# Grouped-query causal attention block followed by a top-two mixture-of-experts feed-forward

A Trainium2 kernel in raw Bass, and a series of changes to it. Each change is traced through the code, then its result is given.

The kernel builds one instruction list per engine in `Queue` objects. `count` numbers the tokens that some later entry waits for, and `play` emits those waits and increments on one semaphore per engine, while each DMA raises a DMA semaphore by 16. The loop over `step` runs the attention as a software pipeline: front stages normalise a 128-row tile, project it, rotate it and split Q, K and V into bfloat16 parts, `pass1` finds score maxima, `pass2` and `weigh` form the softmax products, and back stages project, normalise and route. Banks 3, 4, 5 and 7 rotate through `place`, with `readers` naming the last reader of each bank. The second loop runs ten experts in chunks of split float32r matmuls, accumulates into `ACC` on the vector engine and stores the result.

## The inputs

The reference program's inputs, by name, type and shape:

~~~text
L0_attn_x: float32 [8, 256, 256]
L0_attn_Wq: float32 [256, 256]
L0_attn_Wk: float32 [256, 64]
L0_attn_Wv: float32 [256, 64]
L0_attn_Wo: float32 [256, 256]
L0_attn_b_out: float32 [256]
L0_ffn_w_router: float32 [8, 256]
L0_ffn_wg: float32 [8, 640, 256]
L0_ffn_wu: float32 [8, 640, 256]
L0_ffn_wd: float32 [8, 256, 640]
L0_ffn_sg: float32 [2, 640, 256]
L0_ffn_su: float32 [2, 640, 256]
L0_ffn_sd: float32 [2, 256, 640]
~~~

## The kernel

This version passes the check below.

~~~python
from contextlib import ExitStack
import concourse.bass as bass
from concourse import mybir
F32 = mybir.dt.float32
F32R = mybir.dt.float32r
BF16 = mybir.dt.bfloat16
F16 = mybir.dt.float16
ALU = mybir.AluOpType
ACT = mybir.ActivationFunctionType
AXX = mybir.AxisListType.X
P = 128
NB = 8
NT = 16
NG = 8
NE = 8
NX = 10
IC = 5
TG = 4
EPS = 1e-5
LEAD = 7
TB = 4
SCALE = 8 ** -0.5
class Token:
    def __init__(self, sem, value=None):
        self.sem, self.value, self.wanted = sem, value, False
class Queue:
    def __init__(self, sem):
        self.sem, self.items = sem, []
    def __call__(self, after, what):
        token = Token(self.sem)
        for t in after:
            if t is not None:
                t.wanted = True
        self.items.append((after, what, token))
        return token
    def dma(self, after, out, in_, sem, count):
        for t in after:
            if t is not None:
                t.wanted = True
        self.items.append((after, lambda e: e.dma_start(out, in_).then_inc(sem, 16), None))
        return Token(sem, 16 * count)
    def count(self):
        n = 0
        for _, _, token in self.items:
            if token is not None and token.wanted:
                n += 1
                token.value = n
    def play(self, eng):
        seen = {}
        for after, what, token in self.items:
            need = {}
            for t in after:
                if t is not None:
                    need[t.sem] = max(need.get(t.sem, 0), t.value)
            for sem, value in need.items():
                if seen.get(sem, 0) < value:
                    eng.wait_ge(sem, value)
                    seen[sem] = value
            if what is None:
                continue
            ins = what(eng)
            if token is not None and token.wanted:
                ins.then_inc(self.sem, 1)
def build(nc, x, wqkv, wo, bout, wr, wffn, rope, cf32, cbf, out):
    ctx = ExitStack()
    with ctx:
        def sem(name):
            return ctx.enter_context(nc.semaphore(name))
        def sb(name, shape, dt, stack=ctx):
            return stack.enter_context(nc.sbuf_tensor(name, shape, dt))
        pe, act, dve, pool, sp = (Queue(sem(n)) for n in ("s_pe", "s_act", "s_dve", "s_pool", "s_sp"))
        PS = ctx.enter_context(nc.psum_tensor("PS", [P, 4096], F32))
        def bank(b, lo=0, hi=512):
            return PS[:, 512 * b + lo:512 * b + hi]
        X1 = sb("X1", [P, NT, 256], F32)
        XH = sb("XH", [P, 2, NT * P], F32R)
        XL = sb("XL", [P, 2, NT * P], F32R)
        RAW = sb("RAW", [P, 3840], F32)
        BN = sb("BN", [P, 48, 6], F32)
        MV = sb("MV", [P, 48, 2], F32)
        VE = sb("VE", [P, 48], F32)
        RS = sb("RS", [P, 48], F32)
        mhalf = sb("mhalf", [P, 1], F32)
        CF = sb("CF", [P, 192], F32)
        identf = CF[:, 0:128]
        LT = CF[:, 128:192]
        ES = sb("ES", [P, NT, NE], F32)
        CMB = sb("CMB", [P, NT, NE], F32)
        CTX = sb("CTX", [P, 2, 2, 256], F32)
        CTT = sb("CTT", [P, 2, 256], F32)
        YY = sb("YY", [P, 2, 256], F32)
        BO = sb("BO", [P, 256], F32)
        WO = sb("WO", [P, 2, 256], F32)
        WRF = sb("WRF", [P, 16], F32)
        WRH = sb("WRH", [P, 16], F32R)
        WRL = sb("WRL", [P, 16], F32R)
        att = ExitStack()
        def ab(name, shape, dt):
            return sb(name, shape, dt, att)
        QT = ab("QT", [P, 3, 16, 256], BF16)
        KAB = ab("KAB", [P, 3, NG, 2, 256], BF16)
        QC = ab("QC", [P, 2, 32, 64], BF16)
        KC = ab("KC", [P, 2, NG, 2, 64], BF16)
        VP = ab("VP", [P, 4, 2, NG, 25], BF16)
        NMT = ab("NMT", [48, 2, 256], BF16)
        NM = ab("NM", [P, 2, 2, 16], F32)
        NR = ab("NR", [P, 2, 16], F32)
        NBF = ab("NBF", [P, 2, 48], BF16)
        PF = ab("PF", [P, 2, 1536], F32)
        PH = ab("PH", [P, 3, 1536], F16)
        PL = ab("PL", [P, 3, 1536], F16)
        WQ = ab("WQ", [P, 2, 384], F32)
        CB = ab("CB", [P, 3 * 128], BF16)
        ident = CB[:, 0:128]
        maskn = CB[:, 128:256]
        maskt = CB[:, 256:384]
        ROPE = ab("ROPE", [P, 2, 16], F32)
        XN = ab("XN", [P, 2, 256], F32)
        XNT = ab("XNT", [P, 2, 256], F32)
        RQ = ab("RQ", [P, 2, 384], F32)
        RA = ab("RA", [P, 320], F32)
        RB = ab("RB", [P, 320], F32)
        RR = ab("RR", [P, 320], F32)
        RT = ab("RT", [P, 320], F32)
        VR = ab("VR", [P, 64], F32)
        CS = ab("CS", [P, 128], F32)
        RC = ab("RC", [P, 16], F32)
        att.close()
        ACC = sb("ACC", [P, NT, 256], F32)
        WH = [sb(f"WH{n}", [P, 3840], F32R) for n in range(2)]
        WL = [sb(f"WL{n}", [P, 3840], F32R) for n in range(2)]
        SS = sb("SS", [P, 2, 512], F32)
        HF = sb("HF", [P, 2, 512], F32)
        HH = sb("HH", [P, 4, 512], F32R)
        HL = sb("HL", [P, 4, 512], F32R)
        RK = sb("RK", [P, 3, 1024], F32)
        SG = sb("SG", [P, 3, 128], F32)
        SM = sb("SM", [P, 2, 16], F32)
        def mm(after, o, l, r, start, stop=True):
            return pe(after, lambda e: e.matmul(o, l, r, start=start, stop=stop, skip_group_check=True))
        def tr(after, o, i, idn):
            return pe(after, lambda e: e.transpose(o, i, idn))
        def actv(after, o, i, func=ACT.Copy, scale=1.0):
            return act(after, lambda e: e.activation(o, i, func, scale=scale))
        def cp(after, o, i):
            return dve(after, lambda e: e.tensor_copy(o, i))
        def tt(after, o, a, b, op):
            return dve(after, lambda e: e.tensor_tensor(o, a, b, op))
        def ts(after, o, i, s1, s2, op0, op1):
            return dve(after, lambda e: e.tensor_scalar(o, i, s1, s2, op0, op1))
        def wide(mask, k):
            return mask.unsqueeze(1).broadcast_to([P, k, 128])
        d_x = [sp.dma([], X1[:, 2 * b:2 * b + 2, :],
                      x[256 * b:256 * b + 256, :].rearrange("(t p) d -> p t d", p=P), sem(f"d_x{b}"), 1)
               for b in range(1)]
        d_cf = sp.dma([], CF[:, :], cf32, sem("d_cf"), 1)
        d_wq = sp.dma([], WQ[:, :, :], wqkv.rearrange("(k p) n -> p k n", p=P), sem("d_wq"), 1)
        d_rp = sp.dma([], ROPE[:, :, :], rope, sem("d_rp"), 1)
        d_cb = sp.dma([], CB[:, :].bitcast(mybir.dt.uint16), cbf, sem("d_cb"), 1)
        d_x += [sp.dma([], X1[:, 2 * b:2 * b + 2, :],
                       x[256 * b:256 * b + 256, :].rearrange("(t p) d -> p t d", p=P), sem(f"d_x{b}"), 1)
                for b in range(1, NB)]
        d_wo = sp.dma([], WO[:, :, :], wo.rearrange("(k p) n -> p k n", p=P), sem("d_wo"), 1)
        d_bo = sp.dma([], BO[:, :], bout, sem("d_bo"), 1)
        d_wr = sp.dma([], WRF[:, :], wr, sem("d_wr"), 1)
        s_nm = [sem(f"d_nm{k}") for k in range(6)]
        s_raw = sem("d_raw")
        def load_expert(e, after):
            return sp.dma(after, RAW[:, :], wffn[e], s_raw, e + 1)
        raw = load_expert(0, [])
        z_mh = pool([], lambda e: e.memset(mhalf[:, :], -0.5))
        z_qc = pool([], lambda e: e.memset(QC[:, :, :, :], 0.0))
        z_kc = pool([], lambda e: e.memset(KC[:, :, :, :, :], 0.0))
        z_kab = pool([], lambda e: e.memset(KAB[:, :, :, :, :], 0.0))
        z_one = pool([z_kc], lambda e: e.memset(KC[:, :, :, :, 48:51], 1.0))
        z_vp = pool([], lambda e: e.memset(VP[:, :, :, :, :], 1.0))
        t_wrh = cp([d_wr], WRH[:, :], WRF[:, :])
        t_wrl = tt([t_wrh], WRL[:, :], WRF[:, :], WRH[:, :].bitcast(F32), ALU.subtract)
        def stats(after, src, i):
            a = dve(after, lambda e: e.bn_stats(BN[:, i, :], src))
            b = dve([a], lambda e: e.bn_aggr(MV[:, i, :], BN[:, i, :]))
            c = ts([b], VE[:, i:i + 1], MV[:, i, 1:2], EPS, None, ALU.add, ALU.bypass)
            return pool([c, z_mh], lambda e: e.tensor_tensor(RS[:, i:i + 1], VE[:, i:i + 1], mhalf[:, :], ALU.pow))
        def normed(after, o, src, i):
            return ts(after, o, src, MV[:, i, 0:1], RS[:, i:i + 1], ALU.subtract, ALU.mult)
        ring = [3, 4, 5, 7]
        readers = {b: [] for b in range(8)}
        turn = [0]
        def place():
            b = ring[turn[0] % len(ring)]
            turn[0] += 1
            return b
        st = {}
        def front_stats(i):
            st["xs", i] = stats([d_x[i // 2]], X1[:, i, :], i)
        def front_norm(i):
            st["xn", i] = normed([st["xs", i], st.get(("xnr", i - 2))], XN[:, i % 2, :], X1[:, i, :], i)
        def front_turn(i):
            c = place()
            for k in range(2):
                t = tr([st["xn", i], d_cf] + readers[c], bank(c, 128 * k, 128 * k + 128),
                       XN[:, i % 2, 128 * k:128 * k + 128], identf)
            st["xnr", i] = t
            e = actv([t, st.get(("qkv", i - 2))], XNT[:, i % 2, :], bank(c, 0, 256))
            readers[c] = [e]
            st["xnt", i] = e
        def front_qkv(i):
            c = place()
            for k in range(2):
                t = mm([st["xnt", i], d_wq] + readers[c], bank(c, 0, 384), XNT[:, i % 2, 128 * k:128 * k + 128],
                       WQ[:, k, :], k == 0, k == 1)
            st["qkv", i] = t
            e = actv([t, st.get(("rqr", i - 2))], RQ[:, i % 2, :], bank(c, 0, 384))
            readers[c] = [e]
            st["rq", i] = e
        def parts_of(i):
            T = i % 2
            r = RQ[:, T, :]
            return (T, r, VP[:, (i // 2) % 4, T, :, :], r[:, 320:384].rearrange("p (h d) -> p h d", d=8),
                    VR[:, :].rearrange("p (h d) -> p h d", d=8),
                    RR[:, :].rearrange("p (h d) -> p h d", d=8), RT[:, :].rearrange("p (h d) -> p h d", d=8),
                    QC[:, T, :, :].rearrange("p h (s d) -> p h s d", d=8),
                    KC[:, T, :, :, :].rearrange("p h u (s d) -> p h u s d", d=8)[:, :, 0, :, :])
        def front_rope(i):
            T, r, vb, v, vr, R, Rt, Q, K = parts_of(i)
            qk = r[:, 0:320].rearrange("p (h d) -> p h d", d=8)
            C = ROPE[:, T, 0:8].unsqueeze(1).broadcast_to([P, 40, 8])
            S = ROPE[:, T, 8:16].unsqueeze(1).broadcast_to([P, 40, 8])
            rb = RB[:, :].rearrange("p (h d) -> p h d", d=8)
            a1 = tt([st["rq", i], d_rp], RA[:, :].rearrange("p (h d) -> p h d", d=8), qk, C, ALU.mult)
            a2 = tt([], rb[:, :, 0:4], qk[:, :, 4:8], S[:, :, 0:4], ALU.mult)
            a3 = tt([], rb[:, :, 4:8], qk[:, :, 0:4], S[:, :, 4:8], ALU.mult)
            st["a3", i] = a3
            st["v1", i] = cp([st.get(("pv", i // 2 - 4)), z_vp], vb[:, :, 0:8], v)
        def front_first(i):
            T, r, vb, v, vr, R, Rt, Q, K = parts_of(i)
            a4 = tt([st["a3", i]], RR[:, :], RA[:, :], RB[:, :], ALU.add)
            st["v2", i] = tt([st["v1", i]], vr, v, vb[:, :, 0:8], ALU.subtract)
            st["q1", i] = cp([a4, z_qc, z_one, st.get(("qtr", i - 2))], Q[:, :, 0:3, :],
                             R[:, 0:32, :].unsqueeze(2).broadcast_to([P, 32, 3, 8]))
        def front_second(i):
            T, r, vb, v, vr, R, Rt, Q, K = parts_of(i)
            cp([st.get(("ktr", i - 2))], K[:, :, 0:4:3, :], R[:, 32:40, :].unsqueeze(2).broadcast_to([P, 8, 2, 8]))
            k1 = cp([], K[:, :, 5, :], R[:, 32:40, :])
            v3 = cp([st["v2", i]], vb[:, :, 8:16], vr)
            st["q2", i] = tt([st["q1", i]], Rt[:, 0:32, :], R[:, 0:32, :], Q[:, :, 0, :], ALU.subtract)
            st["k2", i] = tt([k1], Rt[:, 32:40, :], R[:, 32:40, :], K[:, :, 0, :], ALU.subtract)
            v4 = tt([v3], vb[:, :, 16:24], vr, vb[:, :, 8:16], ALU.subtract)
            st["rqr", i] = v4
            st["v", i] = v4
        def front_third(i):
            T, r, vb, v, vr, R, Rt, Q, K = parts_of(i)
            q3 = cp([st["q2", i]], Q[:, :, 3:5, :], Rt[:, 0:32, :].unsqueeze(2).broadcast_to([P, 32, 2, 8]))
            k3 = cp([st["k2", i]], K[:, :, 1:5:3, :], Rt[:, 32:40, :].unsqueeze(2).broadcast_to([P, 8, 2, 8]))
            st["q4", i] = tt([q3], Q[:, :, 5, :], Rt[:, 0:32, :], Q[:, :, 3, :], ALU.subtract)
            k4 = tt([k3], K[:, :, 2, :], Rt[:, 32:40, :], K[:, :, 1, :], ALU.subtract)
            st["k5", i] = cp([k4], KC[:, T, :, 1, :], KC[:, T, :, 0, :])
        def spread_q(i, m):
            b, T = i // 2, i % 2
            c = place()
            o = bank(c).bitcast(BF16)
            for n in range(8):
                p = 8 * m + n
                t = tr([st["q4", i], d_cb] + readers[c], o[:, 128 * n:128 * n + 128],
                       QC[:, T, 2 * p:2 * p + 2, :].rearrange("p h d -> p (h d)"), ident)
            if m == 1:
                st["qtr", i] = t
            e = actv([t, st.get(("p2", 8 * (b - 2) - 1))], QT[:, b % 3, 8 * m:8 * m + 8, 128 * T:128 * T + 128],
                     o.rearrange("p (n t) -> p n t", t=128))
            readers[c] = [e]
            st["qt", i] = e
        def spread_k(i):
            b, T = i // 2, i % 2
            c = place()
            o = bank(c).bitcast(BF16)
            for n in range(NG):
                t = tr([st["k5", i], d_cb] + readers[c], o[:, 128 * n:128 * n + 128],
                       KC[:, T, n, :, :].rearrange("p u d -> p (u d)"), ident)
            st["ktr", i] = t
            kv = o.rearrange("p (n t) -> p n t", t=128)
            old = st.get(("p2", 8 * (b - 2) - 1))
            actv([t, old, z_kab], KAB[0:64, b % 3, :, 0, 128 * T:128 * T + 128], kv[0:64])
            e = actv([], KAB[64:128, b % 3, :, 1, 128 * T:128 * T + 128], kv[64:128])
            readers[c] = [e]
            st["kt", i] = e
        def pass1(n):
            b, g = n // 8, n % 8
            u = b % 3
            h, q = n // 4 % 2, n % 4
            w = [st["qt", 2 * b + 1], st["kt", 2 * b + 1]]
            c = place()
            mm(w + readers[c], bank(c).rearrange("p (a t) -> p a t", a=4), ident, wide(maskn, 4), True, False)
            for j in range(2):
                t = mm([], bank(c, 256 * j, 256 * j + 256), QT[:, u, 2 * g + j, 0:128],
                       KAB[:, u, g, :, 0:128], False)
            readers[c] = [most([t, st.get(("nmr", n // 4 - 2))], NM[:, h, 0, 4 * q:4 * q + 4],
                               bank(c).rearrange("p (h t) -> p h t", t=128))]
            for j in range(2):
                c = place()
                o = bank(c).rearrange("p (a t) -> p a t", a=2)
                mm(readers[c], o[:, :, 128:256], ident, wide(maskn, 2), True, False)
                t = mm([], bank(c), QT[:, u, 2 * g + j, 128:256],
                       KAB[:, u, g, :, :].rearrange("p a t -> p (a t)"), False)
                r = most([t], NM[:, h, 1, 4 * q + 2 * j:4 * q + 2 * j + 2], o)
                readers[c] = [r]
            st["p1", n] = r
        def most(after, o, i):
            return dve(after, lambda e: e.tensor_reduce(o, i, AXX, ALU.max, negate=True))
        def neg_parts(m):
            src = NM[:, m % 2, :, :].rearrange("p t (i a) -> p t a i", a=2)
            nb = NBF[:, :, :].rearrange("p t (a s i) -> p t a s i", a=2, s=3)
            nr = NR[:, :, :].rearrange("p t (a i) -> p t a i", a=2)
            a = cp([st["p1", 4 * m + 3], st.get(("nbt", m - 1))], nb[:, :, :, 0, :], src)
            b = tt([a], nr, src, nb[:, :, :, 0, :], ALU.subtract)
            st["nmr", m] = b
            c = cp([b], nb[:, :, :, 1, :], nr)
            st["nb", m] = tt([c], nb[:, :, :, 2, :], nr, nb[:, :, :, 1, :], ALU.subtract)
        def neg_turn(m):
            c = place()
            o = bank(c, 0, 128).bitcast(BF16)
            for T in range(2):
                t = tr([st["nb", m]] + readers[c], o[0:48, 128 * T:128 * T + 128], NBF[:, T, :], ident)
            st["nbt", m] = t
            e = actv([t, st.get(("nmt", m - 2))], NMT[:, m % 2, :], o[0:48, :])
            readers[c] = [e]
            b, h = m // 2, m % 2
            for a in range(2):
                for s in range(3):
                    k = 3 * a + s
                    r = sp.dma([e, st.get(("p2", 4 * (m - 1)))],
                               QT[64 * a + 48 + s:64 * a + 49 + s, b % 3, 8 * h:8 * h + 8, :],
                               NMT[24 * a + 8 * s:24 * a + 8 * s + 8, m % 2, :], s_nm[k], m + 1)
                    st["row", m, k] = r
            st["nmt", m] = r
        def pass2(n):
            b, g = n // 8, n % 8
            u = b % 3
            w = readers[0] + [st["row", n // 4, k] for k in range(6)]
            for a in range(2):
                o = bank(a).rearrange("p (j t) -> p j t", j=2)
                mm(w, o[:, :, 0:128], ident, wide(maskt, 2), True, False)
                w = []
                mm([], o, KAB[:, u, g, a, 0:128], QT[:, u, 2 * g:2 * g + 2, :], False)
            o = bank(2).rearrange("p (a j t) -> p a j t", a=2, j=2)
            mm([], bank(2).rearrange("p (a t) -> p a t", a=4), ident, wide(maskt, 4), True, False)
            for a in range(2):
                t = mm([], o[:, a, :, :], KAB[:, u, g, a, 128:256], QT[:, u, 2 * g:2 * g + 2, 128:256], False)
            st["p2", n] = t
            pf, ph, pl = PF[:, n % 2, :], PH[:, n % 3, :], PL[:, n % 3, :]
            e = actv([t, st.get(("lo", n - 2)), st.get(("hi", n - 2))], pf, PS[:, 0:1536], ACT.Exp, SCALE)
            readers[0] = [e]
            st["e", n] = e
        def parts(n):
            pf, ph, pl = PF[:, n % 2, :], PH[:, n % 3, :], PL[:, n % 3, :]
            h = actv([st["e", n], st.get(("pvg", n - 3))], ph, pf)
            st["hi", n] = h
            st["lo", n] = pool([h], lambda e: e.tensor_tensor(pl, pf, ph, ALU.subtract))
        def weigh(n):
            b, g = n // 8, n % 8
            vp = VP[:, b % 4, :, g, :]
            w = [st["hi", n], st["lo", n], st["v", 2 * b], st["v", 2 * b + 1]]
            if g % 2 == 0:
                w.append(st.get(("flush", n - 1)))
            for h4 in range(4):
                j, a = h4 // 2, h4 % 2
                c = 512 * a + 256 * j
                d = 1024 + 256 * a + 128 * j
                for T in range(2):
                    o = bank(6, 200 * T + 100 * (g % 2) + 25 * h4, 200 * T + 100 * (g % 2) + 25 * h4 + 25)
                    blocks = [(c, 0)] if T == 0 else [(c + 128, 0), (d, 1)]
                    for m, (at, kb) in enumerate(blocks):
                        for part in (PH, PL):
                            t = mm(w, o, part[:, n % 3, at:at + 128], vp[:, kb, :],
                                   m == 0 and part is PH, m == len(blocks) - 1 and part is PL)
                            w = []
            st["pvg", n] = t
            if g == 7:
                st["pv", b] = t
            if g % 2 == 1:
                src = bank(6, 0, 400).rearrange("p (h k) -> p h k", k=25)
                cs = CS[:, :].rearrange("p (h d) -> p h d", d=8)
                r1 = dve([t, st.get(("flush", n - 2))],
                         lambda e: e.reciprocal(RC[:, :], src[:, :, 24]))
                r2 = dve([], lambda e: e.tensor_reduce(
                    cs, src[:, :, 0:24].rearrange("p h (s d) -> p h d s", d=8), AXX, ALU.add))
                q = g // 2
                r3 = tt([r2, st.get(("ctr", 2 * b - 3))],
                        CTX[:, b % 2, :, 64 * q:64 * q + 64].rearrange("p t (h d) -> p t h d", d=8),
                        CS[:, :].rearrange("p (t h d) -> p t h d", t=2, d=8),
                        RC[:, :].rearrange("p (t h) -> p t h", t=2).unsqueeze(3).broadcast_to([P, 2, 8, 8]),
                        ALU.mult)
                st["flush", n] = r3
        def back_turn(i):
            b, T = i // 2, i % 2
            c = place()
            for k in range(2):
                t = tr([st["flush", 8 * b + 7]] + readers[c], bank(c, 128 * k, 128 * k + 128),
                       CTX[:, b % 2, T, 128 * k:128 * k + 128], identf)
            st["ctr", i] = t
            e = actv([t, st.get(("wo", i - 2))], CTT[:, T, :], bank(c, 0, 256))
            readers[c] = [e]
            st["ctt", i] = e
        def back_out(i):
            T = i % 2
            c = place()
            for k in range(2):
                t = mm([st["ctt", i], d_wo] + readers[c], bank(c, 0, 256), CTT[:, T, 128 * k:128 * k + 128],
                       WO[:, k, :], k == 0, k == 1)
            st["wo", i] = t
            y = tt([t, d_bo, st.get(("x2t", i - 2))], YY[:, T, :], bank(c, 0, 256), BO[:, :], ALU.add)
            readers[c] = [y]
            st["ys", i] = stats([y], YY[:, T, :], 16 + i)
        def back_norm(i):
            T = i % 2
            n1 = normed([st["ys", i]], YY[:, T, :], YY[:, T, :], 16 + i)
            x1 = tt([n1], X1[:, i, :], X1[:, i, :], YY[:, T, :], ALU.add)
            st["x1", i] = x1
            st["x1s", i] = stats([x1], X1[:, i, :], 32 + i)
        def back_norm2(i):
            T = i % 2
            st["x2", i] = normed([st["x1s", i], st.get(("x2t", i - 2))], YY[:, T, :], X1[:, i, :], 32 + i)
        def back_turn2(i):
            T = i % 2
            c = place()
            for k in range(2):
                t = tr([st["x2", i]] + readers[c], bank(c, 128 * k, 128 * k + 128),
                       YY[:, T, 128 * k:128 * k + 128], identf)
            st["x2t", i] = t
            src = bank(c, 0, 256).rearrange("p (k t) -> p k t", k=2)
            h = actv([t], XH[:, :, 128 * i:128 * i + 128], src)
            l = tt([h], XL[:, :, 128 * i:128 * i + 128], src, XH[:, :, 128 * i:128 * i + 128].bitcast(F32),
                   ALU.subtract)
            readers[c] = [l]
            st["xl", i] = l
        def back_route(i):
            c = place()
            w = [st["xl", i], t_wrl] + readers[c]
            n = 0
            for k in range(2):
                for a, r in ((XH, WRH), (XH, WRL), (XL, WRH), (XL, WRL)):
                    t = mm(w if n == 0 else [], bank(c, 0, 8), a[:, k, 128 * i:128 * i + 128],
                           r[:, 8 * k:8 * k + 8], n == 0, n == 7)
                    n += 1
            e = actv([t], ES[:, i, :], bank(c, 0, 8), ACT.Exp, -1.0)
            readers[c] = [e]
            st["es", i] = e
        WD = {}
        def split_piece(e, m, after):
            c = slice(768 * m, 768 * m + 768)
            hi, lo = WH[e % 2], WL[e % 2]
            h = actv([raw] + after, hi[:, c], RAW[:, c])
            l = tt([h], lo[:, c], RAW[:, c], hi[:, c].bitcast(F32), ALU.subtract)
            WD[e, m] = l
            return l
        def spread_q0(i):
            spread_q(i, 0)
        def spread_q1(i):
            spread_q(i, 1)
        FRONT = [(front_stats, -25), (front_norm, -24), (front_turn, -22), (front_qkv, -21), (front_rope, -20), (front_first, -19), (front_second, -18), (front_third, -17), (spread_q0, -14), (spread_q1, -13), (spread_k, -12)]
        BACK = [(back_turn, 11), (back_out, 12), (back_norm, 14), (back_norm2, 15), (back_turn2, 17), (back_route, 18)]
        START = -8
        def step(n):
            if 0 <= n < 64:
                pass2(n)
            if 0 <= n + LEAD < 64:
                pass1(n + LEAD)
            if 0 <= n - 2 < 64:
                weigh(n - 2)
            if 0 <= n < 64:
                parts(n)
            if 0 <= n + LEAD < 64 and (n + LEAD) % 4 == 3:
                neg_parts((n + LEAD) // 4)
            if (n + LEAD - 1) % 4 == 3 and 0 <= n + LEAD - 1 < 64:
                neg_turn((n + LEAD - 1) // 4)
            for b in range(NB):
                r = n - 8 * b
                for T in range(2):
                    i = 2 * b + T
                    for what, at in FRONT:
                        if n == max(8 * b + at + 4 * T, START):
                            what(i)
                    for what, at in BACK:
                        if r == at + TB * T:
                            what(i)
        for n in range(START, 66):
            step(n)
        over = [st["pvg", 63], st["hi", 63], st["lo", 63], st["flush", 63], st["es", NT - 5]]
        ring[:] = [6, 7]
        readers[6] = [st["flush", 63]]
        def routing():
            over = [st["es", i] for i in range(NT)]
            es = ES[:, :, :].rearrange("p t e -> p (t e)")
            sg = SG[:, 0, :]
            a = ts(over, SG[:, 1, :], es, 1.0, None, ALU.add, ALU.bypass)
            b = dve([a], lambda e: e.reciprocal(sg, SG[:, 1, :]))
            f = sg.rearrange("p (t e) -> p t e", e=8).unsqueeze(2).broadcast_to([P, NT, 8, 8])
            m = sg.unsqueeze(2).broadcast_to([P, 128, 8])
            g = RK[:, 0, :]
            q = RK[:, 1, :]
            v4 = "p (t e f) -> p t e f"
            c = tt([b], g.rearrange(v4, t=NT, e=8), f, m.rearrange("p (t e) f -> p t e f", e=8), ALU.is_gt)
            d = tt([], q.rearrange(v4, t=NT, e=8), f, m.rearrange("p (t e) f -> p t e f", e=8), ALU.is_equal)
            k = tt([d], RK[:, 2, :].rearrange("p (t k) -> p t k", t=NT), q.rearrange("p (t k) -> p t k", t=NT),
                   LT.unsqueeze(1).broadcast_to([P, NT, 64]), ALU.mult)
            h = tt([k], q, g, RK[:, 2, :], ALU.add)
            r = dve([h], lambda e: e.tensor_reduce(SG[:, 1, :], q.rearrange("p (n f) -> p n f", f=8), AXX, ALU.add))
            s = ts([r], SG[:, 2, :], SG[:, 1, :], 1.5, None, ALU.is_lt, ALU.bypass)
            w = tt([s], SG[:, 1, :], sg, SG[:, 2, :], ALU.mult)
            u = dve([w], lambda e: e.tensor_reduce(SM[:, 0, :], SG[:, 1, :].rearrange("p (t e) -> p t e", e=8),
                                                   AXX, ALU.add))
            z = dve([u], lambda e: e.reciprocal(SM[:, 1, :], SM[:, 0, :]))
            return tt([z], CMB[:, :, :], SG[:, 1, :].rearrange("p (t e) -> p t e", e=8),
                      SM[:, 1, :].unsqueeze(2).broadcast_to([P, NT, 8]), ALU.mult)
        NC = NX * TG * IC
        gu = [readers[0], readers[0] + readers[3]]
        dn = [readers[4], readers[5]]
        fs = {}
        comb = None
        s_out = sem("d_out")
        d_out = None
        def chunk_up(n):
            e, tg, ic = n // (TG * IC), n // IC % TG, n % IC
            r = n % 2
            hi, lo = WH[e % 2], WL[e % 2]
            w = gu[r] + [st["xl", 4 * tg + q] for q in range(4)]
            w += [WD[e, ic]]
            for m in range(2):
                o = bank(2 * r + m)
                k6 = 0
                for k in range(2):
                    at = 768 * ic + 256 * m + 128 * k
                    xh = XH[:, k, 512 * tg:512 * tg + 512]
                    xl = XL[:, k, 512 * tg:512 * tg + 512]
                    for l, x_ in ((hi, xh), (hi, xl), (lo, xh)):
                        t = mm(w, o, l[:, at:at + 128], x_, k6 == 0, k6 == 5)
                        w = []
                        k6 += 1
                fs["g" if m == 0 else "u", n] = t
            s = actv([fs["g", n], fs.get(("h", n - 2))] + (over if n == 0 else []), SS[:, n % 2, :], bank(2 * r), ACT.Silu)
            h = tt([s, fs["u", n], fs.get(("hh", n - 2)), fs.get(("hl", n - 2))], HF[:, n % 2, :], SS[:, n % 2, :],
                   bank(2 * r + 1), ALU.mult)
            gu[r] = [s, h]
            fs["h", n] = h
            q = actv([h, fs.get(("d", n - 4))], HH[:, n % 4, :], HF[:, n % 2, :])
            fs["hh", n] = q
            fs["hl", n] = tt([q], HL[:, n % 4, :], HF[:, n % 2, :], HH[:, n % 4, :].bitcast(F32), ALU.subtract)
        def chunk_down(n):
            e, tg, ic = n // (TG * IC), n // IC % TG, n % IC
            hi, lo = WH[e % 2], WL[e % 2]
            at = 768 * ic + 512
            w = [fs["hh", n], fs["hl", n]]
            if ic == 0:
                w += dn[0] + dn[1]
            for q in range(4):
                o = bank(4 + q // 2, 256 * (q % 2), 256 * (q % 2) + 256)
                for m, (l, r_) in enumerate(((HH, hi), (HH, lo), (HL, hi))):
                    t = mm(w, o, l[:, n % 4, 128 * q:128 * q + 128], r_[:, at:at + 256],
                           ic == 0 and q % 2 == 0 and m == 0, ic == IC - 1 and m == 2)
                    w = []
            fs["d", n] = t
            if ic < IC - 1:
                return None
            for q in range(4):
                i = 4 * tg + q
                o = bank(4 + q // 2, 256 * (q % 2), 256 * (q % 2) + 256)
                acc = ACC[:, i, :]
                prev = fs.get(("acc", i))
                if e == 0:
                    a = cp([t], acc, o)
                elif e == 1:
                    a = tt([t, prev], acc, o, acc, ALU.add)
                else:
                    a = stt([t, prev, comb], acc, o, CMB[:, i, e - 2:e - 1], acc)
                fs["acc", i] = a
                dn[q // 2] = [a]
            if e == NX - 1:
                for q in range(4):
                    i = 4 * tg + q
                    fs["fs", i] = stats([fs["acc", i]], ACC[:, i, :], i)
                return tg
            return None
        def stt(after, o, i, s, a):
            return dve(after, lambda e: e.scalar_tensor_tensor(out=o, in0=i, scalar=s, in1=a,
                                                               op0=ALU.mult, op1=ALU.add))
        ends = []
        def finish(tg):
            for q in range(4):
                i = 4 * tg + q
                n1 = normed([fs["fs", i]], ACC[:, i, :], ACC[:, i, :], i)
                y = tt([n1], X1[:, i, :], X1[:, i, :], ACC[:, i, :], ALU.add)
                ends.append(sp.dma([y], out[128 * i:128 * i + 128, :], X1[:, i, :], s_out, len(ends) + 1))
        first = [split_piece(0, m, over) for m in range(5)]
        raw = load_expert(1, [first[-1]])
        for n in range(NC + 2):
            if 66 + n < 90:
                step(66 + n)
            if n < NC:
                chunk_up(n)
            if n == 24:
                comb = routing()
            if n >= 2:
                tg = chunk_down(n - 2)
                if tg is not None:
                    finish(tg)
            e, r = n // (TG * IC), n % (TG * IC)
            if r >= 3 and (r - 3) % 3 == 0 and (r - 3) // 3 < 5 and e + 1 < NX:
                m = (r - 3) // 3
                after = [fs["d", TG * IC * e - 1]] if e >= 1 else over
                last = split_piece(e + 1, m, after)
                if m == 4 and e + 2 < NX:
                    raw = load_expert(e + 2, [last])
        sp([ends[-1]], None)
        for q in (pe, act, dve, pool, sp):
            q.count()
        block = ctx.enter_context(nc.Block())
        @block.sync
        def _(eng):
            sp.play(eng)
        @block.gpsimd
        def _(eng):
            pool.play(eng)
        @block.scalar
        def _(eng):
            act.play(eng)
        @block.vector
        def _(eng):
            dve.play(eng)
        @block.tensor
        def _(eng):
            pe.play(eng)
def _constants():
    import numpy as np
    inv = np.float32(1.0) / np.float32([1.0, 10.0, 100.0, 1000.0])
    ang = (np.arange(256, dtype=np.float32)[:, None] * inv[None, :]).astype(np.float32).astype(np.float64)
    c, s = np.cos(ang), np.sin(ang)
    rope = np.concatenate([c, c, -s, s], 1).astype(np.float32)
    rope = np.ascontiguousarray(rope.reshape(2, 128, 16).transpose(1, 0, 2))
    cf = np.zeros((128, 192), np.float32)
    cf[:, :128] = np.eye(128)
    cf[:, 128:] = np.tril(np.ones((8, 8)), -1).reshape(1, 64)
    big = -1e30
    mn = np.triu(np.full((128, 128), big), 1)
    mt = np.tril(np.full((128, 128), big), -1)
    cb = np.concatenate([np.eye(128), mn, mt], 1)
    return rope, cf, (cb.astype(np.float32).view(np.uint32) >> 16).astype(np.uint16)
def kernel(L0_attn_x, L0_attn_Wq, L0_attn_Wk, L0_attn_Wv, L0_attn_Wo, L0_attn_b_out, L0_ffn_w_router,
           L0_ffn_wg, L0_ffn_wu, L0_ffn_wd, L0_ffn_sg, L0_ffn_su, L0_ffn_sd):
    import numpy as np
    import concourse.bacc as bacc
    from concourse.bass_utils import run_bass_kernel_spmd
    rope, cf, cb = _constants()
    g = np.concatenate([np.asarray(L0_ffn_sg), np.asarray(L0_ffn_wg)], 0)
    u = np.concatenate([np.asarray(L0_ffn_su), np.asarray(L0_ffn_wu)], 0)
    d = np.concatenate([np.asarray(L0_ffn_sd), np.asarray(L0_ffn_wd)], 0)
    w1 = np.stack([g, u], 1).reshape(10, 2, 5, 128, 2, 128).transpose(0, 5, 2, 1, 4, 3)
    w2 = d.reshape(10, 256, 5, 128).transpose(0, 3, 2, 1)
    wffn = np.concatenate([w1.reshape(10, 128, 5, 512), w2], 3).reshape(10, 128, 3840)
    data = {
        "x": np.asarray(L0_attn_x).reshape(2048, 256),
        "wqkv": np.concatenate([np.asarray(L0_attn_Wq), np.asarray(L0_attn_Wk), np.asarray(L0_attn_Wv)], 1),
        "wo": np.asarray(L0_attn_Wo),
        "bout": np.broadcast_to(np.asarray(L0_attn_b_out)[None, :], (128, 256)),
        "wr": np.asarray(L0_ffn_w_router).T.reshape(2, 128, 8).transpose(1, 0, 2).reshape(128, 16),
        "wffn": wffn,
        "rope": rope,
        "cf32": cf,
        "cbf": cb,
    }
    nc = bacc.Bacc("TRN2", target_bir_lowering=False, num_devices=1)
    arrays, args = {}, []
    for name, a in data.items():
        a = np.ascontiguousarray(a)
        arrays["in_" + name] = a
        args.append(nc.dram_tensor("in_" + name, a.shape, mybir.dt.from_np(a.dtype), kind="ExternalInput").ap())
    args.append(nc.dram_tensor("out_0", (2048, 256), F32, kind="ExternalOutput").ap())
    build(nc, *args)
    r = run_bass_kernel_spmd(nc, [arrays], core_ids=[0])
    return r.results[0]["out_0"].reshape(8, 256, 256)
~~~

## The check

Each version is built for the chip and then run in the instruction-level simulator with its race detector on. The run must end, and the outputs must be finite and agree with the reference within bounds. A version can fail by a data race (a PSUM bank conflict among them), a semaphore race, a deadlock, NaN or inf, wrong values, a read of memory that it has not written, or a refusal by the build. The simulator fills memory that was never written with NaN and refuses most reads of bytes that still belong to an earlier tile.

## Change 1, to the kernel above

~~~diff
--- before.py
+++ after.py
@@ -153,8 +153,8 @@
         d_x = [sp.dma([], X1[:, 2 * b:2 * b + 2, :],
                       x[256 * b:256 * b + 256, :].rearrange("(t p) d -> p t d", p=P), sem(f"d_x{b}"), 1)
                for b in range(1)]
-        d_cf = sp.dma([], CF[:, :], cf32, sem("d_cf"), 1)
-        d_wq = sp.dma([], WQ[:, :, :], wqkv.rearrange("(k p) n -> p k n", p=P), sem("d_wq"), 1)
+        d_cf = act.dma([], CF[:, :], cf32, sem("d_cf"), 1)
+        d_wq = act.dma([], WQ[:, :, :], wqkv.rearrange("(k p) n -> p k n", p=P), sem("d_wq"), 1)
         d_rp = sp.dma([], ROPE[:, :, :], rope, sem("d_rp"), 1)
         d_cb = sp.dma([], CB[:, :].bitcast(mybir.dt.uint16), cbf, sem("d_cb"), 1)
         d_x += [sp.dma([], X1[:, 2 * b:2 * b + 2, :],
~~~

The change issues the loads of `CF` and `WQ` from the `act` queue instead of the `sp` queue, keeping their semaphores `d_cf` and `d_wq`. Two things are to be checked: whether every reader of `CF` and `WQ` is ordered behind the full count of `d_cf` or `d_wq`, and whether the values `count` assigns to `s_act` tokens match the increments that `play` emits with the two loads in that queue.

`CF` has two parts. The transposes in `front_turn` list `d_cf`, so `play` emits a wait for 16 on the PE queue before the first of them, and `back_turn` and `back_turn2` come later on that same queue. `LT` is read in `routing` behind the `es` tokens, and each `es` follows a PE matmul issued after that wait. `WQ` is read only in `front_qkv`, which lists `d_wq`. Each semaphore serves one DMA, and the Trainium skill's "DMA: Bandwidth & Descriptors" says that the full 16 means all data has landed and that ACT may issue plain loads. Every reader is therefore behind its load.

`Queue.dma` appends its entry with `None` as token. `count` skips such entries, and `play` adds no `then_inc(self.sem, 1)` for them, so the two loads neither take a number on `s_act` nor raise it. Numbers and increments agree. Both entries have an empty `after` and stand first in the `act` list, so they issue at once and no wait precedes them.

Verdict: it passes the check.

Result: the version passed the check.

## Change 2, to the kernel above

~~~diff
--- before.py
+++ after.py
@@ -459,6 +459,7 @@
         FRONT = [(front_stats, -25), (front_norm, -24), (front_turn, -22), (front_qkv, -21), (front_rope, -20), (front_first, -19), (front_second, -18), (front_third, -17), (spread_q0, -14), (spread_q1, -13), (spread_k, -12)]
         BACK = [(back_turn, 11), (back_out, 12), (back_norm, 14), (back_norm2, 15), (back_turn2, 17), (back_route, 18)]
         START = -8
+        SECOND = -8 + 2
         def step(n):
             if 0 <= n < 64:
                 pass2(n)
@@ -473,15 +474,11 @@
             if (n + LEAD - 1) % 4 == 3 and 0 <= n + LEAD - 1 < 64:
                 neg_turn((n + LEAD - 1) // 4)
             for b in range(NB):
-                r = n - 8 * b
-                for T in range(2):
-                    i = 2 * b + T
-                    for what, at in FRONT:
-                        if n == max(8 * b + at + 4 * T, START):
-                            what(i)
-                    for what, at in BACK:
-                        if r == at + TB * T:
-                            what(i)
+                for stages, lag in ((FRONT, 4), (BACK, TB)):
+                    for what, at in stages:
+                        for T in range(2):
+                            if n == max(8 * b + at + lag * T, START if b == 0 else SECOND):
+                                what(2 * b + T)
         for n in range(START, 66):
             step(n)
         over = [st["pvg", 63], st["hi", 63], st["lo", 63], st["flush", 63], st["es", NT - 5]]
~~~

The change makes `step` go stage by stage, visiting both tiles of a block within each stage, and starts blocks after the first no earlier than `SECOND`. Two things are to be checked: whether `RA`, `RB`, `RR`, `RT` and `VR` keep one tile's values until that tile's last read, and whether every token looked up with `st.get` for tile `i - 2` is recorded before its lookup.

At step -8 every front stage of block 0 is due for both tiles, since `at + 4 * T` is at most -8 for all of them. The new loops call `front_rope(0)` and then `front_rope(1)`, and only after both `front_first(0)`. `RA`, `RB`, `RR`, `RT` and `VR` have no tile dimension. Tile 1's `a1` waits for `st["rq", 1]`, the fourth ACT copy after two `XNT` and one `RQ`. That chain leads back to tile 1's `front_norm`, the last of 2 + 6 + 2 = 10 DVE instructions. Tile 0's `a1` is the next one, so no wait orders the two writes of `RA`. Tile 0's `a4`, queued later, would also add tile 1's `RA` and `RB`, a wrong sum on a chip too.

The lookups hold. Block b - 1 records `xnr`, `qkv`, `rqr`, `qtr` and `ktr` at offsets -30, -29, -26, -21 and -20 against lookups at -24, -22, -21, -19 and -18. Where the lower limits make steps equal, the lower block is visited first.

The second write of `RA` is a race.

Verdict: it fails with a data race.

Result: the version failed with a data race.

~~~text
RaceCondition: Single-core race (core 0)
WRITE(RA) without proper synchronization with prior op WRITE(RA) which is DVE instruction #11, but this WRITE is only synchronized with DVE instructions through #10.
Prior Instruction I-2050 : DVE TensorTensor wait:S[d_rp]>=16 out=[dt.float32@RA_set:[[320, 128], [1, 320]]] in=[dt.float32@RQ_set:[[768, 128], [1, 320]], dt.float32@ROPE_set:[[32, 128], [0, 40], [1, 8]]] op=AluOpType.mult 
Current Instruction I-2055 : DVE TensorTensor wait:S[s_act]>=4 out=[dt.float32@RA_set:[[320, 128], [1, 320]]] in=[dt.float32@RQ_set+384:[[768, 128], [1, 320]], dt.float32@ROPE_set+16:[[32, 128], [0, 40], [1, 8]]] op=AluOpType.mult 
~~~

## Change 3, on top of change 1

~~~diff
--- before.py
+++ after.py
@@ -150,6 +150,7 @@
             return dve(after, lambda e: e.tensor_scalar(o, i, s1, s2, op0, op1))
         def wide(mask, k):
             return mask.unsqueeze(1).broadcast_to([P, k, 128])
+        st = {}
         d_x = [sp.dma([], X1[:, 2 * b:2 * b + 2, :],
                       x[256 * b:256 * b + 256, :].rearrange("(t p) d -> p t d", p=P), sem(f"d_x{b}"), 1)
                for b in range(1)]
@@ -169,18 +170,19 @@
             return sp.dma(after, RAW[:, :], wffn[e], s_raw, e + 1)
         raw = load_expert(0, [])
         z_mh = pool([], lambda e: e.memset(mhalf[:, :], -0.5))
-        z_qc = pool([], lambda e: e.memset(QC[:, :, :, :], 0.0))
-        z_kc = pool([], lambda e: e.memset(KC[:, :, :, :, :], 0.0))
-        z_kab = pool([], lambda e: e.memset(KAB[:, :, :, :, :], 0.0))
+        z_qc = pool([], lambda e: e.memset(QC[:, :, :, 48:64], 0.0))
+        z_kc = pool([], lambda e: e.memset(KC[:, :, :, :, 48:64], 0.0))
         z_one = pool([z_kc], lambda e: e.memset(KC[:, :, :, :, 48:51], 1.0))
-        z_vp = pool([], lambda e: e.memset(VP[:, :, :, :, :], 1.0))
-        t_wrh = cp([d_wr], WRH[:, :], WRF[:, :])
-        t_wrl = tt([t_wrh], WRL[:, :], WRF[:, :], WRH[:, :].bitcast(F32), ALU.subtract)
+        z_vp = pool([], lambda e: e.memset(VP[:, :, :, :, 24:25], 1.0))
+        def clear(u, after):
+            z = KAB[:, u, :, :, :].bitcast(F32)
+            a = pool([after], lambda e: e.memset(z[64:128, :, 0, :], 0.0))
+            st["z", u] = st["z"] = pool([a], lambda e: e.memset(z[0:64, :, 1, :], 0.0))
         def stats(after, src, i):
             a = dve(after, lambda e: e.bn_stats(BN[:, i, :], src))
             b = dve([a], lambda e: e.bn_aggr(MV[:, i, :], BN[:, i, :]))
             c = ts([b], VE[:, i:i + 1], MV[:, i, 1:2], EPS, None, ALU.add, ALU.bypass)
-            return pool([c, z_mh], lambda e: e.tensor_tensor(RS[:, i:i + 1], VE[:, i:i + 1], mhalf[:, :], ALU.pow))
+            return pool([c, z_mh, st.get("z")], lambda e: e.tensor_tensor(RS[:, i:i + 1], VE[:, i:i + 1], mhalf[:, :], ALU.pow))
         def normed(after, o, src, i):
             return ts(after, o, src, MV[:, i, 0:1], RS[:, i:i + 1], ALU.subtract, ALU.mult)
         ring = [3, 4, 5, 7]
@@ -190,9 +192,10 @@
             b = ring[turn[0] % len(ring)]
             turn[0] += 1
             return b
-        st = {}
         def front_stats(i):
             st["xs", i] = stats([d_x[i // 2]], X1[:, i, :], i)
+            if i in (1, 3, 5):
+                clear(i // 2, st["xs", i])
         def front_norm(i):
             st["xn", i] = normed([st["xs", i], st.get(("xnr", i - 2))], XN[:, i % 2, :], X1[:, i, :], i)
         def front_turn(i):
@@ -279,7 +282,7 @@
             st["ktr", i] = t
             kv = o.rearrange("p (n t) -> p n t", t=128)
             old = st.get(("p2", 8 * (b - 2) - 1))
-            actv([t, old, z_kab], KAB[0:64, b % 3, :, 0, 128 * T:128 * T + 128], kv[0:64])
+            actv([t, old, st["z", b % 3]], KAB[0:64, b % 3, :, 0, 128 * T:128 * T + 128], kv[0:64])
             e = actv([], KAB[64:128, b % 3, :, 1, 128 * T:128 * T + 128], kv[64:128])
             readers[c] = [e]
             st["kt", i] = e
@@ -459,6 +462,7 @@
         FRONT = [(front_stats, -25), (front_norm, -24), (front_turn, -22), (front_qkv, -21), (front_rope, -20), (front_first, -19), (front_second, -18), (front_third, -17), (spread_q0, -14), (spread_q1, -13), (spread_k, -12)]
         BACK = [(back_turn, 11), (back_out, 12), (back_norm, 14), (back_norm2, 15), (back_turn2, 17), (back_route, 18)]
         START = -8
+        SECOND = -8 + 1
         def step(n):
             if 0 <= n < 64:
                 pass2(n)
@@ -473,17 +477,16 @@
             if (n + LEAD - 1) % 4 == 3 and 0 <= n + LEAD - 1 < 64:
                 neg_turn((n + LEAD - 1) // 4)
             for b in range(NB):
-                r = n - 8 * b
-                for T in range(2):
-                    i = 2 * b + T
-                    for what, at in FRONT:
-                        if n == max(8 * b + at + 4 * T, START):
-                            what(i)
-                    for what, at in BACK:
-                        if r == at + TB * T:
-                            what(i)
+                for stages, lag in ((FRONT, 4), (BACK, TB)):
+                    for what, at in stages:
+                        for T in range(2):
+                            if n == max(8 * b + at + lag * T, START if b == 0 else SECOND):
+                                what(2 * b + T)
         for n in range(START, 66):
             step(n)
+            if n == 0:
+                t_wrh = cp([d_wr], WRH[:, :], WRF[:, :])
+                t_wrl = tt([t_wrh], WRL[:, :], WRF[:, :], WRH[:, :].bitcast(F32), ALU.subtract)
         over = [st["pvg", 63], st["hi", 63], st["lo", 63], st["flush", 63], st["es", NT - 5]]
         ring[:] = [6, 7]
         readers[6] = [st["flush", 63]]
~~~

The change narrows the start-up memsets, clears `KAB` by slot in a chain with `stats`, moves the `WRH`/`WRL` split to step 0, and runs `step` stage by stage over both tiles. Two things are to be checked: whether `RA`, `RB`, `RR`, `RT` and `VR` keep each tile's values until their last read, and whether the `st["z"]` chain orders both `KAB` memsets before their readers without a circular wait.

`RA`, `RB`, `RR`, `RT` and `VR` hold one tile each. At step -8 all front stages of block 0 are due for T = 0 and T = 1, and the stage loop is outside the tile loop. The DVE queue thus holds 3 + 3 instructions of `stats`, two of `front_norm`, then `front_rope(0)` and `front_rope(1)`; the `WRH` split now comes after step 0. Tile 1's `a1` waits for `s_act` at 4, its `RQ` copy, which rests on tile 1's `front_norm`, the eighth DVE instruction. Tile 0's `a1` is the ninth, so no wait orders the second write of `RA` behind the first. `front_first(0)` comes after both and would add tile 1's products, a wrong result on a chip too.

In `clear` the first memset waits for `st["xs", i]`, the second for the first, and the next power in `stats` for `st["z"]`. Each waits for an entry queued before it, so no circle forms, and `spread_k` is behind both memsets. That place holds; the overwritten `RA` is the race.

Verdict: it fails with a data race.

Result: the version failed with a data race.

~~~text
RaceCondition: Single-core race (core 0)
WRITE(RA) without proper synchronization with prior op WRITE(RA) which is DVE instruction #9, but this WRITE is only synchronized with DVE instructions through #8.
Prior Instruction I-2061 : DVE TensorTensor wait:S[d_rp]>=16 out=[dt.float32@RA_set:[[320, 128], [1, 320]]] in=[dt.float32@RQ_set:[[768, 128], [1, 320]], dt.float32@ROPE_set:[[32, 128], [0, 40], [1, 8]]] op=AluOpType.mult 
Current Instruction I-2066 : DVE TensorTensor wait:S[s_act]>=4 out=[dt.float32@RA_set:[[320, 128], [1, 320]]] in=[dt.float32@RQ_set+384:[[768, 128], [1, 320]], dt.float32@ROPE_set+16:[[32, 128], [0, 40], [1, 8]]] op=AluOpType.mult 
~~~
